# A change to a kernel

A Trainium2 kernel in raw Bass. Each change is traced through the code before it is run; then its result is given, and at the end why.

## The inputs

From the reference program:

~~~python
kernel_name = 'mk_seq_preln_d2_jaxref_r8_9fd5c4'
~~~

The reference program's inputs, by name, type and shape:

~~~text
L0_attn_hidden_states: float32 [1, 1024, 256]
L0_attn_w_qkv: float32 [256, 8192]
L0_attn_w_z: float32 [256, 4096]
L0_attn_w_b: float32 [256, 32]
L0_attn_w_a: float32 [256, 32]
L0_attn_conv_w: float32 [8192, 4]
L0_attn_dt_bias: float32 [32]
L0_attn_A_log: float32 [32]
L0_attn_norm_gamma: float32 [128]
L0_attn_w_out: float32 [4096, 256]
L0_ffn_W1: float32 [512, 256]
L0_ffn_b1: float32 [512]
L0_ffn_W2: float32 [512, 512]
L0_ffn_b2: float32 [512]
L0_ffn_W3: float32 [256, 512]
L0_ffn_b3: float32 [256]
L1_attn_Wq: float32 [256, 256]
L1_attn_bq: float32 [256]
L1_attn_Wk: float32 [256, 256]
L1_attn_bk: float32 [256]
L1_attn_Wv: float32 [256, 256]
L1_attn_bv: float32 [256]
L1_attn_Wo: float32 [256, 256]
L1_attn_bo: float32 [256]
L1_ffn_w_norm: float32 [256]
L1_ffn_w_router: float32 [256, 32]
L1_ffn_w_gate: float32 [32, 256, 176]
L1_ffn_w_up: float32 [32, 256, 176]
L1_ffn_w_down: float32 [32, 176, 256]
L1_ffn_sw_gate: float32 [256, 704]
L1_ffn_sw_up: float32 [256, 704]
L1_ffn_sw_down: float32 [704, 256]
L1_ffn_w_shared_gate: float32 [256, 1]
~~~

## The kernel

This version passes the check below. Parts that the changes do not touch are left out, as marked.

~~~python
from contextlib import ExitStack
import concourse.bass as bass
from concourse import mybir
ALU = mybir.AluOpType
ACT = mybir.ActivationFunctionType
AX_X = mybir.AxisListType.X
F32 = mybir.dt.float32
U32 = mybir.dt.uint32
P = 128
T = 1024
D = 256
KD = D // P
NT = T // P
# ... lines 14 to 28 left out
    def sem(self, name, stage=None):
        stage = stage or self.stage
        if self.outer:
            return self.outer.sem(name, stage)
        self.sems.append(self.stack.enter_context(self.nc.semaphore(f"{stage}_{name}")))
        return self.sems[-1]
# ... lines 35 to 46 left out
def layernorm_transposed(nc, a, x, hT, ident, eps, prefetch=None, rms_weight=None, weight_ready=None, xn=None, x_loaded=(), ident_loaded=None):
# ... lines 48 to 126 left out
HK = 16
HD = 2
C = NT
IT = C * HD
BLK = 32
NB = P // BLK
HALF = P // 2
G_, NGAM, GAM, TAIL, GAMC, BETA = range(6)
NQ = 6
STEPS = range(HK + 2)
INVERT = range(0, HK)
AHEAD = range(0, HK - 1)
SCAN = range(1, HK + 1)
FINISH = range(2, HK + 2)
class Uses:
    def __init__(self, sem, names, steps, before=0):
        self.sem, self.names = sem, names if callable(names) else (lambda h: names)
        self.steps, self.start = steps, {}
# ... lines 145 to 148 left out
    def base(self, h):
        return self.start[h]
    def done(self, h, name):
        return self.start[h] + list(self.names(h)).index(name) + 1
    def end(self, h):
        return self.start[h + 1]
    def ahead(self, h, name):
        return self.done(h, name) - 1
QUANTA = [(c, part) for c in range(C) for part in range(3) if (c, part) != (0, 0)]
NQUANTA = len(QUANTA)
def rows(text, n=NQUANTA):
    table = {int(k): names.split() for k, names in (line.split(":") for line in text.strip().splitlines())}
    return [table.get(k, []) for k in range(n)]
def banked(table):
    return [[(name.split("/")[0], int(name.split("/")[1])) for name in row] for row in table]
PE_PLAN = banked(rows("""
0: z0/0
1: p0/-1
2: norm_q/0 p1/-1
3: z1/3
4: z2/2
5: decay0/3 decay1/0 decay2/1 decay3/2
6: p2/-1
7: kk0/3 p3/-1
8: kk1/0
9: attn0/1
10: attn1/2
# ... lines 176 to 185 left out
21: out2/2
22: out3/1
"""))
PE_FIRST = banked(rows("""
1: p0/-1 p1/-1
2: norm_q/0
4: p2/-1 p3/-1
5: kk0/3 p4/-1 p5/-1
6: kk1/0
7: decay0/3 decay1/0 decay2/1 decay3/2 p6/-1 p7/-1
8: attn0/1
# ... lines 197 to 251 left out
ACT_SECOND = [[name for name in LATER if LATER[name] == k] + [name for name in row if name not in LATER] for k, row in enumerate(ACT_PLAN)]
ACT_LAST = rows("""
0: gamma flip0 flip1 flip2 flip3
""")
DVE_PLAN = rows("""
0: kt
1: variance
2: norm_q
3: tap00 tap01
4: tap02
5: decay0 decay1 vt0
6: decay2 decay3 vt1
7: factors turn
8: tap10
9: tap11
10: tap12
11: scales attn0
# ... lines 269 to 275 left out
20: inverse0 out0
21: tap32 out1
22: inverse1 out2 out3
""")
DVE_FIRST = rows("""
0: kt
2: norm_q tap00 tap01 tap02
3: vt0
4: vt1
6: tap10 tap11 tap12
7: decay0 decay1 decay2 decay3 tap20 tap21 tap22
8: attn0
9: attn1
10: turn scales tap30 tap31 tap32
16: inverse0
17: inverse1
# ... lines 292 to 307 stand in the diff
    return {0: PE_FIRST, 1: PE_SECOND, HK + 1: PE_LAST}.get(h, PE_PLAN)
def bank_of(h, name):
    return next(b for row in plan(h) for n, b in row if n == name)
def bank_plan(h, bank):
    return [name for row in plan(h) for name, b in row if b == bank and belongs(h, name)]
def pe_row(h, k):
# ... lines 314 to 319 stand in the diff
    with ExitStack() as stack:
        a = Alloc(nc, stack, "gdn")
        first = {"w_in": a.sb("w_in", [P, KD, 4 * P]), "w_ba": a.sb("w_ba", [P, KD, 64]), "conv_w": a.sb("conv_w", [P, HK, 4, 4]),
                 "dt_bias": a.sb("dt_bias", [P, 32]), "A_log": a.sb("A_log", [P, 32]), "gamma": a.sb("gamma", [P, 1]),
                 "own_row": a.sb("own_row", [P, BLK // 2, BLK])}
        loaded = {n: a.sem(f"{n}_loaded") for n in list(first) + CONSTS}
        x_loaded = [a.sem(f"x{i}_loaded") for i in range(4)]
        tiles = NT // len(x_loaded)
        def load(sp, n):
            src = d[n][0] if n == "w_in" else d[n]
            sp.dma_start(first[n][:], src.to_broadcast([P, 32]) if n in ("dt_bias", "A_log") else src).then_inc(loaded[n], 16)
        def first_loads(sp):
            for i, s in enumerate(x_loaded):
                mine = slice(tiles * i, tiles * (i + 1))
# ... lines 334 to 347 left out
def heads(nc, outer, a, x, hT, consts, d, first, loaded, lend, bqk, s_attn):
    ident, upto = consts["ident"], consts["upto"]
    w_in, conv_w, gamma, own_row = (first[n] for n in ("w_in", "conv_w", "gamma", "own_row"))
    coef = a.sb("coef", [P, NQ, HK, IT])
# ... lines 352 to 355 left out
    w_z = a.sb("w_z", [P, KD, HD * P])
    w_o = a.sb("w_o", [P, HD, D])
    y = [a.sb(f"y{j}", [P, T]) for j in range(4)]
    kT = [a.sb(f"kT{i}", [P, T]) for i in range(3)]
    qT = [a.sb(f"qT{i}", [P, T]) for i in range(2)]
    k_tok = [a.sb(f"k_tok{i}", [P, C, P]) for i in range(2)]
# ... lines 362 to 365 left out
    q_root = [a.sb(f"q_root{i}", [P, C]) for i in range(2)]
# ... lines 367 to 386 left out
    X = a.sb("X", [P, HD, P])
    O1 = a.sb("O1", [P, HD, P])
    Dl = a.sb("Dl", [P, HD, P])
    Dt = a.sb("Dt", [P, HD, P])
# ... lines 391 to 397 left out
    fac = a.sb("fac", [P, IT])
    ogT = a.sb("ogT", [P, 2, NB, C, BLK])
    ogT_last = ogT[:].rearrange("p h q i j -> p (h q i j)").rearrange("p (a b) -> p a b", b=P)
    sum_T = x[:].rearrange("p a b -> p (a b)").rearrange("p (f t) -> p f t", f=KD)
    x_in = [y[u // 2][:, 512 * (u % 2):512 * (u % 2) + 512] for u in range(4)]
    k_rows = nc.dram_tensor("keys_by_tokens", (BLK, NB * C, NB, BLK), F32, kind="Internal").ap()
    v_rows = nc.dram_tensor("values_by_tokens", (NB, BLK, NB, HD * C * BLK), F32, kind="Internal").ap()
    og_cols = [nc.dram_tensor(f"outputs_by_features{i}", (NB, BLK, NB, C * BLK), F32, kind="Internal").ap() for i in range(2)]
    def parts(ap, sizes):
        ap, at, out = ap.rearrange("p a b -> p (a b)"), 0, []
        for n in sizes:
# ... lines 409 to 419 left out
    cum_rows = nc.dram_tensor("cum_dram", (2, HK * IT, P), F32, kind="Internal").ap()
# ... lines 421 to 430 left out
    bank = [a.psum([P, 4, P]) for i in range(4)]
    bank_a = a.psum([P, 4, P])
# ... lines 433 to 438 left out
    def per_head(sem, *names, before=0, steps=INVERT):
        return Uses(a.sem(sem), names, steps, before)
    full = [Uses(a.sem(f"bank{b}_full"), lambda h, b=b: bank_plan(h, b), STEPS) for b in range(4)]
# ... lines 442 to 449 stand in the diff
    pair_full = per_head("pair_full", "0", "1", "2", "3", before=4, steps=AHEAD)
    pair_base = per_head("pair_base_written", "0", "1", "2", "3", before=4, steps=AHEAD)
    conv_done = per_head("conv_tap_done", *[f"{j}{t}" for j in range(4) for t in range(3)], before=12, steps=AHEAD)
    w_in_ready = per_head("w_in_loaded", "w", steps=AHEAD)
    w_z_ready = per_head("w_z_loaded", "w", steps=SCAN)
    w_o_ready = per_head("w_o_loaded", "w", steps=FINISH)
    k_ready = per_head("keys_ready", "k", before=1, steps=AHEAD)
# ... lines 457 to 469 left out
    u_loaded = per_head("inverse_blocks_loaded", "0", "1", "2", "3")
    xh_ready = per_head("inverse_blocks_turned", "0", "2", "1")
    x10_ready = per_head("x10_written", "it")
    uf_ready = per_head("inverse_decayed", "0", "1")
    tail_dve = Uses(a.sem("tail_vector"), ["rqs", "rq2", "var0", "var", "fac"], FINISH)
    normed = Uses(a.sem("outputs_normalised"), ["0", "1", "2", "3"], FINISH)
    tail_pow = per_head("tail_pow", "it", steps=FINISH)
    s_const = a.sem("constants_ready")
    kt_staged, vt_staged, ot_staged = (per_head(f"{n}_blocks_turned", *names, steps=steps) for n, names, steps in (
        ("keys", ["it"], INVERT), ("values", ["0", "1"], INVERT), ("outputs", ["0", "1"], range(2, HK + 1))))
    kt_stored, vt_stored = (per_head(f"{n}_blocks_stored", "0", "1", "2", "3") for n in ("keys", "values"))
    ot_stored = [per_head(f"outputs{u}_blocks_stored", "0", "1", "2", "3", steps=range(2, HK + 1)) for u in range(2)]
    kt_loaded, vt_loaded = per_head("keys_by_tokens_loaded", "0", "1", "2", "3"), per_head("values_by_tokens_loaded", "it")
    ot_loaded = [per_head(f"outputs{u}_loaded", "it", steps=range(2, HK + 1)) for u in range(2)]
    v_scaled = per_head("values_scaled", "it")
    s_x_in, s_sum_turned, s_x_summed = (a.sem(n) for n in ("x_loaded_again", "sum_turned", "x_summed"))
    gamma_in = per_head("output_weights_scaled", "it", steps=FINISH)
    stats, mv = a.sb("ln_stats", [P, NT, 6]), a.sb("ln_mv", [P, NT, 2])
    spread, root, rstd, shift = (a.sb(f"ln_{n}", [P, NT]) for n in ("spread", "root", "rstd", "shift"))
    ln = Uf[0][:].rearrange("p a b -> p (a b)").rearrange("p (t n) -> p t n", n=D)
    ln_bank = [bank_a, bank_b] + [pair[:, 512 * u:512 * u + 512].rearrange("p (a b) -> p a b", b=P) for u in range(2)]
# ... lines 491 to 502 left out
    s_out, s_sum = a.sem("mlp_out_ready"), a.sem("mlp_out_added")
    s_first_kk, s_first_kneg = (a.sem(n) for n in ("first_kk", "first_kneg"))
    def flat(ap):
        return ap.rearrange("p a b -> p (a b)")
    def wait(eng, use, value, times=1):
        if value > 0:
            eng.wait_ge(use.sem, value * times)
    with nc.Block() as block:
        @block.sync
        def _(sp):
# ... lines 513 to 519 left out
            def load_key_blocks(h):
                if h > 1:
                    sp.wait_ge(xd_stored.sem, xd_stored.base(h) * 16)
                sp.wait_ge(kd_stored.sem, kd_stored.end(h) * 16)
                for g in range(4):
                    sp.dma_start(A0[32 * g:32 * g + 32].rearrange("p i j -> p (i j)"),
                                 kd.rearrange("c b i j -> (c b) (i j)")).then_inc(blk_loaded.sem, 16)
            def gate_rows(h):
                for sign, rows in enumerate([row_to, row_from]):
                    src = cum_rows[sign, IT * h:IT * (h + 1)].rearrange("(g s) t -> g s t", g=4)
# ... lines 530 to 554 left out
            def key_block_stores(h):
                for name in ("kk0", "kk1"):
                    b = bank_of(h, name)
                    sp.wait_ge(free[b].sem, free[b].done(h, name))
                store_key_blocks(h + 1)
            def store_keys(h):
                sp.wait_ge(kt_staged.sem, kt_staged.end(h))
                wait(sp, kt_loaded, kt_loaded.base(h), 16)
                for b in range(NB):
                    src = flat(k_tok[h % 2][BLK * b:BLK * (b + 1)]).rearrange("p (n j) -> p n j", j=BLK)
                    sp.dma_start(k_rows[:, :, b], src).then_inc(kt_stored.sem, 16)
            def load_keys(h):
                sp.wait_ge(kt_stored.sem, kt_stored.end(h) * 16)
                for b in range(NB):
                    sp.dma_start(flat(k_tok[h % 2][BLK * b:BLK * (b + 1)]),
                                 k_rows[:, C * b:C * (b + 1)].rearrange("i c a j -> i (c a j)")).then_inc(kt_loaded.sem, 16)
            def store_values(h):
                sp.wait_ge(vt_staged.sem, vt_staged.end(h))
                wait(sp, vt_loaded, vt_loaded.base(h), 16)
                for b in range(NB):
                    src = v_s[h % 2][BLK * b:BLK * (b + 1)].rearrange("p q e c j -> p q (e c j)")
                    sp.dma_start(v_rows[:, :, b].rearrange("q i f -> i q f"), src).then_inc(vt_stored.sem, 16)
            def load_values(h):
                sp.wait_ge(vt_stored.sem, vt_stored.end(h) * 16)
                sp.dma_start(v_s[h % 2][:].rearrange("p a e c j -> p (a e c j)"),
                             v_rows.rearrange("q i a f -> (q i) (a f)")).then_inc(vt_loaded.sem, 16)
            def store_outputs(h, u):
                sp.wait_ge(ot_staged.sem, ot_staged.done(h, str(u)))
                wait(sp, ot_loaded[u], ot_loaded[u].base(h), 16)
                for b in range(NB):
                    src = ogT[BLK * b:BLK * (b + 1), u].rearrange("p a i j -> p a (i j)")
                    sp.dma_start(og_cols[u][:, :, b].rearrange("a i f -> i a f"), src).then_inc(ot_stored[u].sem, 16)
            def load_outputs(h, u):
# ... lines 588 to 642 stand in the diff
                        src = d["x"].rearrange("(t p) n -> p t n", p=P)[:, 2 * u:2 * u + 2]
                        sp.dma_start(x_in[u].rearrange("p (t n) -> p t n", n=D), src).then_inc(s_x_in, 16)
                    sp.wait_ge(a_free.sem, a_free.end(h))
                    sp.wait_ge(b_full.sem, b_full.end(h))
                    sp.wait_ge(uf_ready.sem, uf_ready.end(h))
                    sp.wait_ge(q_norm_ready.sem, q_norm_ready.end(h))
                    for n, tile in mlp_tiles.items():
                        src = d[f"mlp_{n}"]
# ... lines 651 to 655 left out
        def _(pe):
# ... lines 657 to 668 left out
            def norms(out, squares):
# ... lines 670 to 679 left out
            def scan_quantum(h, c, part):
                old, cs = (h - 1) % 2, slice(c * P, (c + 1) * P)
                if part == 0:
                    pe.wait_ge(a_free.sem, a_free.ahead(h, f"ks{c}"))
                    pe.matmul(flat(bank_a[:, 0:2]), kT[(h - 1) % 3][:, cs], flat(S[:]), start=True, stop=True).then_inc(a_full.sem, 1)
                    pe.wait_ge(b_free.sem, b_free.ahead(h, f"qs{c}"))
                    pe.matmul(flat(bank_b[:, 0:2]), qT[old][:, cs], flat(S[:]), start=True, stop=True).then_inc(b_full.sem, 1)
                elif part == 1:
                    if h == 1 and c == 0:
# ... lines 689 to 695 stand in the diff
                        rhs = X[:, e] if c else v_s[old][:, :, e, 0]
# ... lines 697 to 703 stand in the diff
                    ins.then_inc(b_full.sem, 1)
                    if c < C - 1:
                        if c == 0:
                            pe.wait_ge(kt_loaded.sem, kt_loaded.end(h - 1) * 16)
                        pe.wait_ge(dt_ready.sem, dt_ready.done(h, f"dt{c}"))
                        pe.matmul(flat(bank_a[:, 0:2]), k_tok[old][:, c], flat(Dt[:]), start=True, stop=True).then_inc(a_full.sem, 1)
            def product(h, name):
                u = int(name[-1]) if name[-1].isdigit() else 0
                par = h % 2
                if name.startswith("p"):
                    if u == 0:
                        pe.wait_ge(w_in_ready.sem, w_in_ready.done(h, "w") * 16)
                    if h == 0 and u % 2 == 0:
                        pe.wait_ge(conv_done.sem, 3 if u == 0 else 12 if u == 2 else conv_done.done(0, f"{u // 2 - 2}2"))
                    elif u % 2 == 0:
                        pe.wait_ge(conv_done.sem, conv_done.ahead(h, f"{u // 2}0"))
                    project(u, pair_of(h, u // 2))
                    return
                b = bank_of(h, name)
                if h == 0 and name == "norm_q":
                    pe.wait_ge(conv_done.sem, 9)
                if name == "z0":
                    pe.wait_ge(w_z_ready.sem, w_z_ready.done(h, "w") * 16)
                elif name == "kk0":
                    pe.wait_ge(k_ready.sem, k_ready.done(h, "k"))
                elif name == "norm_q":
                    pe.wait_ge(act_ready.sem, act_ready.done(h, "sq"))
                elif name == "decay0":
                    pe.wait_ge(s_rows[par], 32 * (h // 2 + 1))
                    for g in range(1, 4):
                        more = free[bank_of(h, f"decay{g}")]
                        wait(pe, more, more.ahead(h, f"decay{g}"))
# ... lines 736 to 753 left out
                    pe.wait_ge(x10_ready.sem, x10_ready.done(h, "it"))
# ... lines 755 to 770 left out
                elif name.startswith("kk"):
                    key_products(bank[b], u, kT[(h + 1) % 3]).then_inc(full[b].sem, 1)
                elif name == "decay0":
                    for s in range(4):
                        for g in range(4):
                            r, out = slice(32 * g, 32 * g + 2), bank[bank_of(h, f"decay{g}")]
                            ins = pe.matmul(out[:, s], row_from[par][r, s], row_to[par][r, s], start=True, stop=True)
                            if s == 3:
                                ins.then_inc(full[bank_of(h, f"decay{g}")].sem, 1)
                elif name.startswith("norm"):
                    norms(flat(bank[b][:]), y[1]).then_inc(full[b].sem, 1)
                elif name.startswith("flip"):
                    for i in range(4):
                        ins = pe.transpose(bank[b][:, i], og[par][:, 4 * u + i], ident[:])
                    ins.then_inc(full[b].sem, 1)
                elif name.startswith("out") and h <= HK:
                    f = slice(P * (u % 2), P * (u % 2) + P)
                    for e in range(HD):
                        ins = pe.matmul(flat(bank[b][:]), w_o[:, e, f], ogT[:, u // 2].rearrange("p q (c e) j -> p e c q j", e=HD)[:, e],
                                        start=e == 0, stop=e == HD - 1)
                    ins.then_inc(full[b].sem, 1)
# ... lines 792 to 939 left out
        def _(act):
# ... lines 941 to 943 left out
            def keys(h, taps):
                act.wait_ge(conv_done.sem, taps)
                act.activation(kT[h % 3][:], y[0][:], ACT.Silu).then_inc(k_ready.sem, 1)
            def key_norms(h):
                act.wait_ge(cb_step.sem, cb_step.done(h, "turned"))
                wait(act, k_root_ready, k_root_ready.base(h))
                for b in range(NB):
                    r = slice(BLK * b, BLK * (b + 1))
                    act.activation(k_norm[r], nd_t[r, b:BLK:NB], ACT.Copy).then_inc(k_norm_ready.sem, 1)
            def scan_quantum(h, c, part):
                if part == 0:
                    act.wait_ge(b_full.sem, b_full.done(h, f"qs{c}"))
                    for e in range(HD):
                        i = c * HD + e
# ... lines 958 to 968 stand in the diff
            def squares(h, c):
                act.wait_ge(og_ready.sem, og_ready.done(h, f"og{c}"))
                if c == 0 and h in FINISH:
                    act.wait_ge(tail_dve.sem, tail_dve.done(h, "var0"))
                for e in range(HD):
                    wait(act, sq_ready, sq_ready.ahead(h, f"sq{c}{e}"))
                    act.activation(junk[:], og[(h - 1) % 2][:, c * HD + e], ACT.Square,
                                   accum_out=ms[:, c * HD + e:c * HD + e + 1]).then_inc(sq_ready.sem, 1)
            def evacuate(h, name):
                par = h % 2
                u = int(name[-1]) if name[-1].isdigit() else 0
                if name.startswith("exp"):
                    b = bank_of(h, f"decay{u}")
                    act.wait_ge(free[b].sem, free[b].done(h, f"decay{u}"))
                    part = flat(Dm[:, 4 * u:4 * u + 4])
# ... lines 984 to 988 left out
                        act.wait_ge(full[b].sem, full[b].done(h, "norm_q"))
# ... lines 990 to 1109 left out
        def _(dve):
# ... lines 1111 to 1118 left out
            def scan_quantum(h, c, part):
                old, it = (h - 1) % 2, c * HD
                if part == 0:
                    dve.wait_ge(a_full.sem, a_full.done(h, f"ks{c}"))
                    if c == 1:
                        dve.wait_ge(v_scaled.sem, v_scaled.end(h - 1))
                    for e in range(HD):
                        out, src = (t[:, e].rearrange("p (a j) -> p a j", j=BLK) for t in (X, bank_a))
# ... lines 1127 to 1136 stand in the diff
                    elif c < C - 1:
                        dve.wait_ge(a_full.sem, a_full.done(h, f"su{c}"))
                        for e in range(HD):
                            ins = dve.scalar_tensor_tensor(S[:, e], S[:, e], coef[:, GAMC, h - 1, it + e:it + e + 1],
                                                           bank_a[:, e], ALU.mult, ALU.add)
                        ins.then_inc(a_free.sem, 1)
# ... lines 1143 to 1147 left out
                    mine = og[old][:, it:it + 2]
# ... lines 1149 to 1171 left out
            def decay_inverse(h, u):
                b = bank_of(h, f"u7_{u}")
                dve.wait_ge(free[b].sem, free[b].done(h, f"u7_{u}"))
                part = Uf[h % 2][:].rearrange("p (e c) i -> p e c i", e=HD)[:, :, 4 * u:4 * u + 4]
                mine = Dm[:].rearrange("p (c e) i -> p e c i", e=HD)[:, :, 4 * u:4 * u + 4]
                dve.tensor_tensor(part, part, mine, ALU.mult).then_inc(uf_ready.sem, 1)
            def norm_factors(h):
                dve.wait_ge(tail_pow.sem, tail_pow.done(h, "it"))
                dve.tensor_tensor(fac[:].rearrange("p (c e) -> p c e", e=HD), rs[:].rearrange("p (c e) -> p c e", e=HD),
                                  bc_last(rqs[:], HD), ALU.mult).then_inc(tail_dve.sem, 1)
            def evacuate(h, name):
                par = h % 2
                u = int(name[-1]) if name[-1].isdigit() else 0
                if name == "kt":
                    dve.wait_ge(k_ready.sem, k_ready.base(h))
                    src = kT[h % 3][:].rearrange("p (c q j) -> p c q j", q=NB, j=BLK)
                    dve.transpose(flat(k_tok[par][:]).rearrange("p (q c j) -> p c q j", q=NB, j=BLK), src).then_inc(kt_staged.sem, 1)
                    return
                if name.startswith("vt"):
                    dve.wait_ge(act_ready.sem, act_ready.done(h, f"v{u}"))
                    src = y[2 + u][:].rearrange("p (c q j) -> p c q j", q=NB, j=BLK)
                    dve.transpose(v_s[par][:, :, u].rearrange("p q c j -> p c q j"), src).then_inc(vt_staged.sem, 1)
                    return
                if name.startswith("ot"):
                    dve.wait_ge(normed.sem, normed.done(h, str(2 * u + 1)))
                    src = og[par][:, C * u:C * (u + 1)].rearrange("p i (a j) -> p i a j", j=BLK)
                    dve.transpose(ogT[:, u].rearrange("p a i j -> p i a j"), src).then_inc(ot_staged.sem, 1)
# ... lines 1199 to 1212 left out
                if name == "scales":
                    block_scales(h + 1)
                    return
                if name.startswith("inverse"):
                    decay_inverse(h, u)
                    return
                b = bank_of(h, name)
                if name == "norm_q":
                    dve.wait_ge(full[b].sem, full[b].done(h, name))
                    dve.transpose(flat(q_rows[:]), flat(bank[b][:])[:, 0:C * BLK]).then_inc(free[b].sem, 1)
                    dve.wait_ge(free[b].sem, free[b].done(h, name))
                    wait(dve, q_root_ready, q_root_ready.base(h))
                    dve.tensor_scalar(q_norm[:], q_rows[:, :, 0], EPS, None, ALU.add).then_inc(q_norm_ready.sem, 1)
                elif name.startswith("out") and h == 2:
                    dve.wait_ge(full[b].sem, full[b].done(h, name))
                    dve.tensor_copy(sum_T[:, u % 2, 512 * (u // 2):512 * (u // 2) + 512], flat(bank[b][:])).then_inc(free[b].sem, 1)
                elif name.startswith("out"):
                    dve.wait_ge(full[b].sem, full[b].done(h, name))
# ... lines 1231 to 1235 left out
                elif name.startswith("attn"):
                    dve.wait_ge(full[b].sem, full[b].done(h, name))
                    dve.wait_ge(dm_ready.sem, dm_ready.done(h, str(2 * u + 1)))
                    for j in range(4):
                        it = 2 * (4 * u + j)
# ... lines 1241 to 1243 left out
                dve.wait_ge(q_root_ready.sem, q_root_ready.done(h - 2, "it"))
# ... lines 1245 to 1327 left out
            dve.wait_ge(tail_pow.sem, tail_pow.done(last, "it"))
# ... lines 1329 to 1362 left out
        def _(pool):
            def normalize(h, u):
                if u == 0:
                    pool.wait_ge(tail_dve.sem, tail_dve.done(h, "fac"))
                mine = og[h % 2][:, 4 * u:4 * u + 4]
                pool.tensor_tensor(mine, mine, bc_last(fac[:, 4 * u:4 * u + 4], P), ALU.mult).then_inc(normed.sem, 1)
# ... lines 1369 to 1404 left out
            pool.wait_ge(loaded["upto"], 16)
            pool.tensor_scalar(limit[:], upto[:], 1e30, -1e30, ALU.mult, ALU.add).then_inc(s_limit, 1)
# ... lines 1407 to 1425 stand in the diff
    return [lend[:, n * KD * D:(n + 1) * KD * D].rearrange("p (k n) -> p k n", k=KD) for n in range(4)]
def attention(nc, x, hT, consts, d, buf, sums, s_zeroed, s_sums, lend, bqk, s_attn, load_experts):
    ident = consts["ident"]
    with ExitStack() as stack:
# ... lines 1430 to 1459 left out
        bank = [score[0][:, 0:512], score[1][:, 0:512], flip[0][:].rearrange("p a b -> p (a b)"), mix[0][:]]
# ... lines 1461 to 1520 left out
        s_ftw, s_o, s_add = a.sem("featsT_written"), a.sem("out_ready"), a.sem("out_added")
        out_bank = [score[0][:, 0:512], score[0][:, 512:1024], score[1][:, 0:512], score[1][:, 512:1024]]
        with nc.Block() as block:
# ... lines 1524 to 1627 left out
            def _(dve):
# ... lines 1629 to 1660 left out
                dve.wait_ge(s_add, NT // 2)
        a.clear_sems()
E = 32
TOPK = 4
FE = 176
FH = FE // 2
FS = 704
# ... lines 1668 to 1674 stand in the diff
    ident = consts["ident"]
    with ExitStack() as stack:
# ... lines 1677 to 1682 left out
        rows = a.sb("rows", [P, NT, XW])
# ... lines 1684 to 1698 left out
        def prefetch(sp):
            for n in names:
                src = d[f"moe_{n}"]
# ... lines 1702 to 1713 left out
    before_, ones = consts["before"], a.sb("ones", [P, P])
# ... lines 1715 to 1739 left out
    s_gp, s_upp, s_silu, s_hsh, s_down, s_add = (a.sem(n) for n in ("gate_ready", "up_ready", "silu_written", "hidden_written",
                                                                 "down_ready", "shared_added"))
# ... lines 1742 to 1872 left out
UN = 4
UB = 6
def experts(nc, a, x, consts, w_gu, gu_loaded, spare, spare_loaded, sums, s_sums, out, be, wd, s_be, s_wd, load_rows, load_down):
    ident = consts["ident"]
# ... lines 1877 to 1883 left out
    part = [a.sb(f"part{i}", [P, NT, D]) for i in range(SUMS)]
# ... lines 1885 to 1887 left out
    yb = [a.psum([P, 512]) for i in range(2)]
    s_tb, s_bt, s_gb, s_sg, s_hh = (a.sem(n) for n in ("rows_flipped", "rowsT_written", "hidden_ready", "silu_written", "hidden_written"))
# ... lines 1890 to 1897 stand in the diff
            for e in range(UN, E):
                ahead = e + UB - UN
                if ahead < E:
                    sp.wait_ge(s_ys, ahead - UB + 1)
                    sp.wait_ge(s_place, ahead - UB + 1)
# ... lines 1903 to 1919 stand in the diff
        @block.gpsimd
        def _(pool):
# ... lines 1922 to 1978 left out
        def _(dve):
# ... lines 1980 to 2003 left out
            for e in range(E + 1):
                if e + 2 < E:
                    rows_out(e + 2)
                if e + 1 < E:
                    hidden(e + 1)
# ... lines 2009 to 2023 stand in the diff
                act.wait_ge(s_gb, e + 1)
                if e >= UN:
# ... lines 2026 to 2038 left out
def program(nc, d, out, stages=4):
    with ExitStack() as stack:
# ... lines 2041 to 2045 left out
        sums = [nc.dram_tensor(f"expert_sum{i}", (T + P, D), F32, kind="Internal").ap() for i in range(SUMS)]
# ... lines 2047 to 2063 left out
        s_out = a.sem("out_written")
# ... lines 2065 to 2130 left out
~~~

## The check

Each version is built for the chip and then run in the instruction-level simulator with its race detector on. The run must end, and the outputs must be finite and agree with the reference within bounds. A version can fail by a data race, a semaphore race, a deadlock, NaN or inf, wrong values, a read of memory that it has not written, or a refusal by the build. The simulator fills memory that was never written with NaN and refuses most reads of bytes that still belong to an earlier tile. The race detector takes semaphore waits and drains, with what follows from them, as order. Queue order serves between TensorE's matmuls and transposes, except in the row-tile case below; on another engine it does not order a compute instruction's write after an earlier compute instruction's read, whatever the distance. It also counts as data races, when nothing orders them, two engines on one PSUM bank and 32-partition quadrant, reads included; two matmuls from different row tiles of one tiling mode into one bank and quadrant; and two Pool instructions in which different Q7 cores both read or both write the same 16 partitions, the cores being counted from each operand's start partition. A wait on an engine's compute instruction covers its earlier compute instructions. Most reads of SBUF or PSUM bytes last written under another tensor's name are refused, padding included.

## Change 1, to the kernel above

~~~diff
--- before.py
+++ after.py
@@ -292,16 +292,26 @@
 """)
 DVE_SECOND = [[name for name in row if name != "turn"] for row in DVE_PLAN]
 DVE_SECOND[13] = ["turn"] + DVE_SECOND[13]
+SP_FIRST = """keys_out keys_in values_out values_in products_out inverse_out products_in inverse_in gates w_in""".split()
+SP_PLAN = """keys_out inverse_out keys_in inverse_in values_out values_in products_out products_in
+outputs_out0 outputs_in0 w_z gates outputs_out1 outputs_in1 w_in w_o""".split()
+POOL_PLAN = """q_root pow norm0 norm1 norm2 norm3 scale solve""".split()
 def belongs(h, name):
     if name.startswith("z"):
         return h in SCAN
     if name.startswith("flip"):
         return h == HK + 1
+    if name in ("w_in", "gates"):
+        return h + 2 < HK
+    if name == "w_z":
+        return h in SCAN and h < HK
+    if name in ("pow", "norm0", "norm1", "norm2", "norm3", "w_o") or name.startswith("outputs"):
+        return h in FINISH and h <= HK
     if name.startswith(("out", "gamma")):
         return h in FINISH
     if name.startswith(("ot", "variance", "factors")):
         return h in FINISH and h <= HK
-    if name.startswith(("kk", "p", "base", "tap", "keys", "norms", "scales")):
+    if name.startswith(("kk", "p", "solve", "base", "tap", "keys", "norms", "scales")):
         return h in AHEAD
     return h in INVERT
 def plan(h):
@@ -314,6 +324,10 @@
     return [name for name, b in plan(h)[k] if belongs(h, name)]
 def act_row(h, k):
     return [name for name in {0: ACT_FIRST, 1: ACT_SECOND, HK + 1: ACT_LAST}.get(h, ACT_PLAN)[k] if belongs(h, name)]
+def sp_row(h):
+    return [name for name in (SP_PLAN if h else SP_FIRST) if belongs(h, name)]
+def pool_row(h):
+    return [name for name in POOL_PLAN if belongs(h, name)]
 def dve_row(h, k):
     return [name for name in {0: DVE_FIRST, 1: DVE_SECOND}.get(h, DVE_PLAN)[k] if belongs(h, name)]
 def gated_delta(nc, x, hT, consts, d, lend, bqk, s_attn):
@@ -442,8 +456,9 @@
     free = [Uses(a.sem(f"bank{b}_free"), lambda h, b=b: bank_plan(h, b), STEPS) for b in range(4)]
     a_names = ["tx0", "su0"] + [f"{n}{c}" for c in range(1, C) for n in ("ks", "tx", "su")][:-1]
     b_names = ["o0"] + [f"{n}{c}" for c in range(1, C) for n in ("qs", "o")]
-    a_full, a_free = per_head("scan_a_full", *a_names, steps=SCAN), per_head("scan_a_free", *a_names, steps=SCAN)
+    a_full, a_free = per_head("scan_a_full", *a_names, steps=SCAN), per_head("scan_a_free", *[n for n in a_names if n[:2] != "tx"], steps=SCAN)
     b_full, b_free = per_head("scan_b_full", *b_names, steps=SCAN), per_head("scan_b_free", *b_names, steps=SCAN)
+    dl_ready = per_head("delta_ready", *[f"dl{c}" for c in range(C)], steps=SCAN)
     dt_ready = per_head("dt_ready", *[f"dt{c}" for c in range(C - 1)], steps=SCAN)
     og_ready = per_head("og_ready", *[f"og{c}" for c in range(C)], steps=SCAN)
     sq_ready = per_head("squares_summed", *[f"sq{c}{e}" for c in range(C) for e in range(HD)], steps=SCAN)
@@ -588,55 +603,52 @@
                 sp.wait_ge(ot_stored[u].sem, ot_stored[u].end(h) * 16)
                 sp.dma_start(ogT[:, u].rearrange("p q i j -> p (q i j)"),
                              og_cols[u].rearrange("a i q f -> (a i) (q f)")).then_inc(ot_loaded[u].sem, 16)
-            store_keys(0)
-            load_keys(0)
-            store_values(0)
-            load_values(0)
-            key_block_stores(0)
-            for h in STEPS:
-                if h in INVERT and h:
+            def transfer(h, name):
+                if name == "keys_out":
                     store_keys(h)
-                if h in INVERT:
+                elif name == "keys_in":
+                    load_keys(h)
+                elif name == "values_out":
+                    store_values(h)
+                elif name == "values_in":
+                    load_values(h)
+                elif name == "inverse_out":
                     wait(sp, a_full, a_full.base(h))
                     sp.wait_ge(solve_step.sem, solve_step.end(h))
                     wait(sp, u_loaded, u_loaded.base(h), 16)
                     for s in range(2):
                         sp.dma_start(xd[:, :, :, s].rearrange("k b n i -> (k b) n i"), XT[64 * s:64 * s + 64]).then_inc(xd_stored.sem, 16)
-                    if h:
-                        load_keys(h)
-                    if h == 0:
-                        load_key_blocks(1)
+                elif name == "inverse_in":
                     sp.wait_ge(xd_stored.sem, xd_stored.end(h) * 16)
                     for b in range(NB):
                         r = slice(BLK * b, BLK * (b + 1))
                         sp.dma_start(Uf[h % 2][r, :, r], xd[:, b].rearrange("k n s i -> (n s) k i")).then_inc(u_loaded.sem, 16)
-                if h in INVERT and h:
-                    store_values(h)
-                    load_values(h)
-                if h in AHEAD and h:
+                elif name == "products_out":
                     key_block_stores(h)
+                elif name == "products_in":
                     load_key_blocks(h + 1)
-                if h in FINISH and h <= HK:
-                    store_outputs(h, 0)
-                    load_outputs(h, 0)
-                if h in SCAN and h < HK:
+                elif name.startswith("outputs_out"):
+                    store_outputs(h, int(name[-1]))
+                elif name.startswith("outputs_in"):
+                    load_outputs(h, int(name[-1]))
+                elif name == "w_z":
                     b = bank_of(h, "z3")
                     sp.wait_ge(full[b].sem, full[b].done(h, "z3"))
                     weights("w_z", w_z_ready, h, w_z)
-                if h + 2 < HK:
+                elif name == "gates":
                     b = bank_of(h, "decay3")
                     sp.wait_ge(full[b].sem, full[b].done(h, "decay3"))
                     gate_rows(h + 2)
-                if h in FINISH and h <= HK:
-                    store_outputs(h, 1)
-                    load_outputs(h, 1)
-                if h + 2 < HK:
+                elif name == "w_in":
                     sp.wait_ge(pair_full.sem, pair_full.done(h, "3"))
                     weights("w_in", w_in_ready, h + 2, w_in)
-                if h in FINISH and h <= HK:
+                elif name == "w_o":
                     b = bank_of(h, "out3")
                     sp.wait_ge(full[b].sem, full[b].done(h, "out3"))
                     weights("w_o", w_o_ready, h - 1, w_o)
+            for h in STEPS:
+                for name in sp_row(h):
+                    transfer(h, name)
                 if h == HK - 1:
                     sp.wait_ge(vt_staged.sem, vt_staged.end(h))
                     for u in range(4):
@@ -689,7 +701,7 @@
                         pe.wait_ge(conv_done.sem, conv_done.end(0))
                     if c % 4 == 0:
                         pe.wait_ge(uf_ready.sem, uf_ready.base(h) - 1 + c // 4)
-                    wait(pe, a_free, a_free.ahead(h, f"tx{c}"))
+                    wait(pe, a_free, a_free.done(h, f"ks{c}") if c else a_free.base(h))
                     if c == 0:
                         pe.wait_ge(v_scaled.sem, v_scaled.end(h - 1))
                     for e in range(HD):
@@ -697,7 +709,7 @@
                         ins = pe.matmul(bank_a[:, e], Uf[old][:, e * C + c], rhs, start=True, stop=True)
                     ins.then_inc(a_full.sem, 1)
                 else:
-                    pe.wait_ge(a_free.sem, a_free.done(h, f"tx{c}"))
+                    pe.wait_ge(dl_ready.sem, dl_ready.done(h, f"dl{c}"))
                     wait(pe, b_free, b_free.ahead(h, f"o{c}"))
                     for e in range(HD):
                         ins = pe.matmul(bank_b[:, e], At[old][:, c * HD + e], Dl[:, e], start=True, stop=True)
@@ -958,11 +970,12 @@
                         ins = act.activation(O1[:, e], bank_b[:, e], ACT.Copy, scale=coef[:, GAM, h - 1, i:i + 1])
                     ins.then_inc(b_free.sem, 1)
                 elif part == 1:
+                    act.wait_ge(a_full.sem, a_full.done(h, f"tx{c}"))
+                    act.activation(flat(Dl[:]), flat(bank_a[:, 0:2]), ACT.Copy).then_inc(dl_ready.sem, 1)
                     if c < C - 1:
-                        act.wait_ge(a_free.sem, a_free.done(h, f"tx{c}"))
                         for e in range(HD):
                             i = c * HD + e
-                            ins = act.activation(Dt[:, e], Dl[:, e], ACT.Copy, scale=coef[:, TAIL, h - 1, i:i + 1])
+                            ins = act.activation(Dt[:, e], bank_a[:, e], ACT.Copy, scale=coef[:, TAIL, h - 1, i:i + 1])
                         ins.then_inc(dt_ready.sem, 1)
                 elif c > 0:
                     squares(h, c - 1)
@@ -1127,10 +1140,7 @@
                         ins = dve.scalar_tensor_tensor(out, src, coef[:, NGAM, h - 1, it + e:it + e + 1],
                                                        v_s[old][:, :, e, c], ALU.mult, ALU.add)
                     ins.then_inc(a_free.sem, 1)
-                elif part == 1:
-                    dve.wait_ge(a_full.sem, a_full.done(h, f"tx{c}"))
-                    dve.tensor_copy(Dl[:], bank_a[:, 0:2]).then_inc(a_free.sem, 1)
-                else:
+                elif part == 2:
                     if c == 0:
                         dve.wait_ge(a_full.sem, a_full.done(h, "su0"))
                         dve.tensor_copy(S[:], bank_a[:, 0:2]).then_inc(a_free.sem, 1)
@@ -1407,19 +1417,22 @@
             pool.wait_ge(loaded["own_row"], 16)
             pool.wait_ge(s_const, 1)
             eliminate(0)
-            for h in STEPS:
-                if h in INVERT:
+            def compute(h, name):
+                if name == "q_root":
                     pool.wait_ge(q_norm_ready.sem, q_norm_ready.done(h, "it"))
                     pool.tensor_tensor(q_root[h % 2][:], q_norm[:], powers[:, C:2 * C], ALU.pow).then_inc(q_root_ready.sem, 1)
-                if h in FINISH and h <= HK:
+                elif name == "pow":
                     pool.wait_ge(tail_dve.sem, tail_dve.done(h, "var"))
                     pool.tensor_tensor(rs[:], var[:], minus_half[:], ALU.pow).then_inc(tail_pow.sem, 1)
-                    for u in range(4):
-                        normalize(h, u)
-                if h in INVERT:
+                elif name.startswith("norm"):
+                    normalize(h, int(name[-1]))
+                elif name == "scale":
                     scale_values(h)
-                if h in AHEAD:
+                elif name == "solve":
                     eliminate(h + 1)
+            for h in STEPS:
+                for name in pool_row(h):
+                    compute(h, name)
 NH = 4
 DH = D // NH
 def lent_weights(lend):
@@ -1668,7 +1681,7 @@
 CAP = 128
 SKIP = 8192.0
 XW = D + E + 1
-SUMS = 2
+SUMS = 3
 QUARTERS = 4
 SH = [(i * P, min(P, FS - i * P)) for i in range((FS + P - 1) // P)]
 def mixture(nc, x, hT, consts, d, w_gu, gu_loaded, buf, sums, s_zeroed, s_sums, out):
@@ -1890,8 +1903,11 @@
     s_ht, s_hht, s_yb, s_ys = (a.sem(n) for n in ("hidden_flipped", "hiddenT_written", "y_ready", "y_weighted"))
     s_summed = [a.sem(f"expert_added{i}") for i in range(SUMS)]
     s_empty, s_place = a.sem("empty_rows_found"), a.sem("places_ready")
-    s_part, s_add, s_out = [a.sem(f"part{i}_loaded") for i in range(2 + QUARTERS)], a.sem("part_added"), a.sem("out_written")
-    HALFT, QT = NT // 2, NT // QUARTERS
+    s_part, s_add, s_out = [a.sem(f"part{i}_loaded") for i in range(SUMS - 1 + QUARTERS)], a.sem("part_added"), a.sem("out_written")
+    QT = NT // QUARTERS
+    ending = [(E - SUMS + n) % SUMS for n in range(SUMS)]
+    def additions(i):
+        return len(range(i, E, SUMS))
     with nc.Block() as block:
         @block.sync
         def _(sp):
@@ -1903,17 +1919,17 @@
                     load_rows(sp, ahead)
                 sp.wait_ge(s_yb, e - UN + 1)
                 load_down(sp, e)
-            sp.wait_ge(s_summed[0], 16 * (E // SUMS))
-            for half in range(2):
-                rows = sums[0][half * HALFT * P:(half + 1) * HALFT * P].rearrange("(t p) n -> p t n", p=P)
-                sp.dma_start(part[0][:, half * HALFT:(half + 1) * HALFT], rows).then_inc(s_part[half], 16)
-            sp.wait_ge(s_summed[1], 16 * (E // SUMS))
+            for n, i in enumerate(ending[:-1]):
+                sp.wait_ge(s_summed[i], 16 * additions(i))
+                sp.dma_start(part[i][:], sums[i][0:T].rearrange("(t p) n -> p t n", p=P)).then_inc(s_part[n], 16)
+            last = ending[-1]
+            sp.wait_ge(s_summed[last], 16 * additions(last))
             for i in range(QUARTERS):
-                rows = sums[1][i * QT * P:(i + 1) * QT * P].rearrange("(t p) n -> p t n", p=P)
-                sp.dma_start(part[1][:, i * QT:(i + 1) * QT], rows).then_inc(s_part[2 + i], 16)
+                rows = sums[last][i * QT * P:(i + 1) * QT * P].rearrange("(t p) n -> p t n", p=P)
+                sp.dma_start(part[last][:, i * QT:(i + 1) * QT], rows).then_inc(s_part[SUMS - 1 + i], 16)
             o = out.rearrange("a (t p) n -> p (a t) n", p=P)
             for i in range(QUARTERS):
-                sp.wait_ge(s_add, 2 + i + 1)
+                sp.wait_ge(s_add, SUMS - 1 + i + 1)
                 mine = slice(i * QT, (i + 1) * QT)
                 sp.dma_start(o[:, mine], x[:, mine]).then_inc(s_out, 16)
             sp.wait_ge(s_out, 16 * QUARTERS)
@@ -2009,15 +2025,17 @@
                 if e >= 1:
                     places(e - 1)
                     y_out(e - 1)
-            for half in range(2):
-                mine = slice(half * HALFT, (half + 1) * HALFT)
-                dve.wait_ge(s_part[half], 16)
-                dve.tensor_tensor(x[:, mine], x[:, mine], part[0][:, mine], ALU.add).then_inc(s_add, 1)
+            for n, i in enumerate(ending[:-1]):
+                dve.wait_ge(s_part[n], 16)
+                if n:
+                    dve.wait_ge(s_add, n)
+                dve.tensor_tensor(x[:], x[:], part[i][:], ALU.add).then_inc(s_add, 1)
             for i in range(QUARTERS):
                 mine = slice(i * QT, (i + 1) * QT)
-                dve.wait_ge(s_part[2 + i], 16)
-                dve.wait_ge(s_add, i // 2 + 1)
-                dve.tensor_tensor(x[:, mine], x[:, mine], part[1][:, mine], ALU.add).then_inc(s_add, 1)
+                dve.wait_ge(s_part[SUMS - 1 + i], 16)
+                if i == 0:
+                    dve.wait_ge(s_add, SUMS - 1)
+                dve.tensor_tensor(x[:, mine], x[:, mine], part[ending[-1]][:, mine], ALU.add).then_inc(s_add, 1)
         @block.scalar
         def _(act):
             def silu(e):
~~~

### Trace

1. Hunks in order.
 - Plans: new `SP_FIRST`, `SP_PLAN`, `POOL_PLAN`; `belongs` gains branches for `w_in`, `gates`, `w_z`, `pow`, `norm0..3`, `w_o`, `outputs*`, and `solve` in the prefix tuple; `sp_row` and `pool_row` are added.
 - Semaphores: `a_free` loses its `tx` names; `dl_ready` is new, 8 per head.
 - SP loop: becomes `transfer(h, name)` over `sp_row(h)`.
 - PE scan: part 1 waits on `a_free` `ks{c}` or `base(h)`; part 2 waits on `dl_ready`.
 - ACT scan: part 1 now copies `bank_a` into `Dl` and scales `Dt` from `bank_a`.
 - DVE scan: its part 1 copy is gone.
 - Pool: loop becomes `compute` over `pool_row(h)`.
 - Experts: `SUMS` 2 to 3, `ending`, `additions`, new loads and adds of `part`.

2. `a_free` counts. `a_names` is tx0 su0 ks1 tx1 su1 ... ks7 tx7, 23 names minus none beyond the dropped su7. Counting: 2 + 7*3 - 1 = 22. Without the 8 tx names, 14 remain: su0 ks1 su1 ... su6 ks7. DVE increments at each ks (7) and each su for c<7 (7), so 14 per head. The counts agree, and the figure "23" above is replaced by 22.

3. Is `bank_a` overwritten while ACT reads it? For c<7 the next write is su{c}, behind `dt_ready.done(h, dt{c})`, and that ACT instruction follows the `Dl` copy. For c=7 the next write is tx0 of the following head, issued after o7, which waits `dl_ready` dl7. DVE's read of ks{c} precedes tx{c} by `a_free.done(h, f"ks{c}")`; at c=0 `a_free.base(h)` includes the previous ks7. No bank conflict on `bank_a`.

4. Is `Dl` or `Dt` overwritten before PE has read it? ACT waits `a_full` tx{c}; PE issued o{c-1} and su{c-1} before tx{c}, and a wait on a PE instruction covers earlier ones. At a head boundary tx0 follows o7. The Trainium skill's TensorE page states that MATMULs complete in program order, so both overwrites are ordered. The `Copy` from PSUM to SBUF is legal for ScalarE under the PSUM page.

5. What went with DVE's removed wait on `a_full` tx{c}? A DVE write of `v_s[h % 2]` at step h must follow DVE's own ks7 read at step h-1. PE's tx7 waits ks7, and o7 follows tx7. DVE's lines that consume o7 are partly left out, but reading `bank_b` for `og` needs `b_full`. `X` is rewritten at ks{c} after `a_full` ks{c}, behind PE's tx{c-1}. SP's `a_free.end(h)` at h=15 no longer covers tx7, but `b_full.end(h)` does, through o7 and dl7.

6. SP order at h=0. `SP_FIRST` gives keys_out, keys_in, values_out, values_in, products_out, inverse_out, products_in, inverse_in, gates, w_in. The old text did store_keys, load_keys, store_values, load_values, key_block_stores, inverse stores, load_key_blocks(1), inverse loads, gates, w_in. Same sequence.

7. Does `belongs` select the same steps as the old guards? Walk each SP name.
 - `values_out`, `values_in`, `inverse_out`, `inverse_in`: no prefix matches, so `h in INVERT`, 0..15. Matches the old code.
 - `products_out`, `products_in`: prefix `p`, so AHEAD, 0..14. Matches.
 - `outputs_*`: caught by the new branch, 2..16. Matches.
 - `w_z` does not begin with `z`; its branch gives 1..15. `w_in` and `gates`: h+2<16. `w_o`: 2..16. All match.
 - `keys_out`, `keys_in`: not z, flip, outputs, out, gamma, ot, variance or factors. The next test holds `"keys"`, so `return h in AHEAD`, 0..14. The old code ran `store_keys(h)` and `load_keys(h)` under `h in INVERT and h`, which includes 15.

8. Is h=15 supplied elsewhere? `sp_row(15)` has no keys_out or keys_in. `transfer` is the only printed caller of `store_keys` and `load_keys`. As far as printed, the `if h == HK - 1` block loads `x` and the mlp tiles only.

9. Follow the counts. `kt_loaded` is `per_head(..., "0","1","2","3")` with steps INVERT: 4 per head, `end(15)` = 64, times 16 = 1024. `load_keys` runs for h=0..14, each with 4 DMAs of 16: 15 * 64 = 960. At scan step h=16, part 2, c=0, PE executes `pe.wait_ge(kt_loaded.sem, kt_loaded.end(h - 1) * 16)`, that is >= 1024. The semaphore stays at 960. For a middle step, h=8: `end(7)` is 32*16 = 512, and keys 0..7 give 512, so it passes. At h=15: `end(14)` = 960, met exactly. Only h=16 blocks.

10. Would anything block or fail earlier at h=15? DVE's `kt` still belongs to INVERT, so it transposes into `k_tok[1]` and increments `kt_staged`. `store_values(15)` waits on its own semaphores. PE stops before su0 of step 16, so DVE waits on `a_full` su0 for ever; no other engine can raise `kt_loaded`.

11. Pool names: `q_root` and `scale` ("scale" does not start with "scales") give INVERT; `pow` and `norm0..3` give 2..16; `solve` gives 0..14. All match the old guards, and `norm_q` is not caught by the exact names.

12. Experts: `ending` = [(29+n)%3] = [2, 0, 1]; additions are 11, 11, 10 for i=0,1,2, total 32. `last` is 1, and expert 31 goes to 31%3 = 1. `s_add` reaches 2 before the quarters, and SP waits 3..6. `part` grows by 8*256*4 = 8192 bytes per partition; the total cannot be formed from the printed lines. The lines that zero the sums are left out.

13. Weighing. The scan handover to ACT is ordered. The certain fault is the name `keys_out`/`keys_in` meeting the existing prefix `keys`, which drops head 15's key transfer and leaves PE at 960 against 1024. A refusal for space from the third `part` tile is possible but unsupported. The forecast is a deadlock at step 16.

Verdict before the run: it deadlocks (chance of passing: 3 in 100).

### Result

The version deadlocked.

~~~text
DeadlockException: Deadlock detected!
simulate(): machine quiescent with 17 timeline(s) still parked — deadlock:
  core 0 I-11778: parked on SemWait { wait: SyncWait { sync_type: semaphore, id: 153, ant_name: Some("heads_scan_a_full"), wait_mode: sem_ge_imm, wait_value: Some(332), wait_reg: None }, receive_overhead_ns: 7 }
  core 0 I-1219: parked on SemWait { wait: SyncWait { sync_type: semaphore, id: 193, ant_name: Some("heads_outputs_blocks_turned"), wait_mode: sem_ge_imm, wait_value: Some(29), wait_reg: None }, receive_overhead_ns: 0 }
  core 0 I-14315: parked on SemWait { wait: SyncWait { sync_type: semaphore, id: 187, ant_name: Some("heads_tail_vector"), wait_mode: sem_ge_imm, wait_value: Some(74), wait_reg: None }, receive_overhead_ns: 35 }
  core 0 I-6065: parked on SemWait { wait: SyncWait { sync_type: semaphore, id: 198, ant_name: Some("heads_keys_by_tokens_loaded"), wait_mode: sem_ge_imm, wait_value: Some(1024), wait_reg: None }, receive_overhead_ns: 12 }
  core 0 I-8898: parked on SemWait { wait: SyncWait { sync_type: semaphore, id: 155, ant_name: Some("heads_scan_b_full"), wait_mode: sem_ge_imm, wait_value: Some(227), wait_reg: None }, receive_overhead_ns: 8 }
[cut]
~~~

## Trying a fix

Steps 7 to 9 found it: `heads_keys_by_tokens_loaded` is parked at 1024 because the `"keys"` prefix denies head 15 its transfers. `heads_scan_a_full` 332 is 15 * 22 + 2, su0 of step 16, behind that wait. The two SP names need `INVERT`; the prefix stays for existing names.

~~~diff
--- before.py
+++ after.py
@@ -302,4 +302,6 @@
     if name.startswith("flip"):
         return h == HK + 1
+    if name in ("keys_out", "keys_in"):
+        return h in INVERT
     if name in ("w_in", "gates"):
         return h + 2 < HK
~~~

Head 15 now runs both key transfers, so the semaphore reaches 16 * 64 = 1024 and su0 of step 16 can issue. The other SP and Pool names match their old guards, and the build evidently accepted the third `part` tile. The remaining risk is in code not reached before: the last scan step, and the expert sums with `SUMS = 3`, whose zeroing and scatter lines are left out. Chance of passing: 87 in 100.

The patched version passed the check.

The run confirms that serving head 15 ends the deadlock, and that the scan handover to ScalarE and the experts with `SUMS = 3` pass this check; the patched version was not run on a chip. The patch cures the fault and gives up no part of the change. It restores the old guard's set of heads and adds no wait beyond those inside the two restored calls for head 15. The forecast's remark about zeroing and scatter lines rests on left-out code.

## Why change 1 failed

The rule comes from the code's own counts: `kt_loaded` is built over INVERT, so each head in that range owes its four DMAs. Before the change, head 0's calls stood in front of the loop and those of heads 1 to 15 under explicit `INVERT` tests, none of which `belongs` touched, and `"keys"` in its AHEAD tuple filtered only the other plans. A chip would hang too, since the Trainium skill's page on debugging hangs lists unsatisfiable semaphore waits as a cause. No run on a chip is shown.

The trace in hindsight. Step 7 decided it by walking every SP name through `belongs`, and step 9 turned it into a semaphore total; both hold. Step 2 writes "23 names" and replaces it with 22 within the step. Step 10's claim that DVE waits on su0 matches the first parked wait.

Step 8 rests partly on left-out lines that begin inside the `mlp_tiles` loop, and step 12's "expert 31 goes to 31%3" on an unprinted rotation. The deadlock settles step 8, and it shows that the build accepted the space raised in step 12. The first run stopped before the experts could be judged by it. The patched version reached them and passed, which agrees with the counts of step 12 and with the scan order of steps 3 to 5.

To carry over. When guarded calls are turned into a table of names filtered by prefixes, run each new name through the existing prefix tests and compare its set of steps with the old guard, the last head included; then compare the semaphore total with the last wait.
